# A change to a kernel

A Trainium2 kernel in raw Bass. Each change is traced through the code before it is run; then its result is given, and at the end why.

## The inputs

The reference program's inputs, by name, type and shape:

~~~text
L0_attn_x: float32 [8, 256, 128]
L0_attn_W_q: float32 [128, 128]
L0_attn_W_k: float32 [128, 128]
L0_attn_W_v: float32 [128, 128]
L0_attn_W_o: float32 [128, 128]
L0_ffn_gate_w: float32 [8, 128]
L0_ffn_shared_gate: float32 [256, 128]
L0_ffn_shared_up: float32 [256, 128]
L0_ffn_shared_down: float32 [128, 256]
L0_ffn_r_gate: float32 [8, 256, 128]
L0_ffn_r_up: float32 [8, 256, 128]
L0_ffn_r_down: float32 [8, 128, 256]
~~~

## The kernel

This version passes the check below. Parts that the changes do not touch are left out, as marked.

~~~python
from contextlib import ExitStack
import concourse.bass as bass
from concourse import mybir
from concourse.alu_op_type import AluOpType as ALU
import numpy as np
ACT = mybir.ActivationFunctionType
AX = mybir.AxisListType
F32 = mybir.dt.float32
BF16 = mybir.dt.bfloat16
I32 = mybir.dt.int32
U32 = mybir.dt.uint32
P = 128
D = 128
B, L = 8, 256
H, DH = 16, 8
F = 256
E = 8
N = B * L
TILES = N // P
CHUNK = 4
CHUNKS = TILES // CHUNK
# ... lines 22 to 29 stand in the diff
PIECES = [(0, 2), (2, 4), (4, 8), (8, 12), (12, 14), (14, TILES)]
LOAD_OF = [k for k, (j0, j1) in enumerate(LOADS) for j in range(j0, j1)]
ROW = D + 1
EPS = 1e-5
KROWS = 64
MCOL = 6 * DH
QUADS = H // 4
def build(nc, x_in, wqkv_in, wo_in, wgate_in, shgu_in, shdn_in, rgu_in, rdn_in, tab_in, tabb_in, out):
    ctx = ExitStack()
    with ctx:
        def sb(name, shape, dt):
            return ctx.enter_context(nc.sbuf_tensor(name, shape, dt))
        def sem(name):
            return ctx.enter_context(nc.semaphore(name))
        def sems(name, n):
            return [sem(f"{name}{i}") for i in range(n)]
        x = sb("x", [P, TILES, D], F32)
        wqkv = sb("wqkv", [D, 3 * D], F32)
        wo = sb("wo", [D, D], F32)
        wgate = sb("wgate", [D, E], F32)
# ... lines 50 to 54 left out
        tabb = sb("tabb", [P, TABB_COLS], BF16)
# ... lines 56 to 69 left out
        identb = tabb[:, 0:P]
        upper = tabb[:, P:2 * P]
        onesb = tabb[:, 2 * P:3 * P]
        stats = sb("stats", [P, TILES, 6], F32)
        meanvar = sb("meanvar", [P, TILES, 2], F32)
        rstd = sb("rstd", [P, TILES], F32)
        neghalf = sb("neghalf", [P, TILES], F32)
# ... lines 77 to 82 stand in the diff
        onehot = sb("onehot", [P, TILES, E], F32)
        onehotb = sb("onehotb", [P, TILES, E], BF16)
        tanh_half = sb("tanh_half", [P, TILES], F32)
        score = sb("score", [P, TILES], F32)
        table_use = sb("table_use", [P, 3], F32)
# ... lines 88 to 100 left out
        xs = sb("xs", [P, TILES, ROW], F32)
# ... lines 102 to 110 left out
        yg = xs[:, :, 0:D]
# ... lines 112 to 123 left out
        parts = [sb(f"parts{u}", [P, 2, 2, 2, H // 2, KROWS], BF16) for u in range(2)]
        qkT = [sb(f"qkT{u}", [P, 2, 2, H // 4, L], BF16) for u in range(2)]
        vstage = sb("vstage", [P, 2, 2, D], F32)
        vx = [sb(f"vx{u}", [P, 2, H, 32], F32) for u in range(2)]
        negmax = sb("negmax", [P, 2, 2, H], F32)
        mrem = sb("mrem", [P, 2, H // 2], F32)
# ... lines 130 to 133 left out
        oT = sb("oT", [D, L], F32)
        bank = [ctx.enter_context(nc.psum_tensor(f"bank{i}", [P, 512], F32)) for i in range(8)]
        work, sbank, stbank, pvbank = bank[0:2], bank[2:4], bank[4:7], bank[7]
        gate_bank, up_bank, down_bank, rank_bank = bank[4:6], bank[6:8], bank[1], bank[2]
        gT_bank, gu_bank, hT_bank, ry_bank = bank[4:6], bank[6:8], bank[3], bank[2]
        logits_bank = ((bank[3], bank[7]), (bank[3], bank[0]))
        rank = rank_bank[:, 0:(TILES + 1) * E]
        def logits_of(n, b):
# ... lines 142 to 155 stand in the diff
        expert_ready = sem("expert_ready")
        sg_filled, su_filled, ssilu, sh_ready, sy_filled, sy_added = (sem(n) for n in ("sg_filled", "su_filled", "ssilu", "sh_ready", "sy_filled", "sy_added"))
        xg_loaded = sems("xg_loaded", len(LOADS))
        gT_filled, gT_copied, gu_filled, rsilu, rh_ready = (sem(n) for n in ("gT_filled", "gT_copied", "gu_filled", "rsilu", "rh_ready"))
        hT_filled, hT_copied, ry_filled, ys_ready = (sem(n) for n in ("hT_filled", "hT_copied", "ry_filled", "ys_ready"))
        y_scattered, y_loaded = sems("y_scattered", 2), sems("y_loaded", len(PIECES))
        ffn_added, out_stored = sem("ffn_added"), sem("out_stored")
        dve_step, pool_step = sem("dve_step"), sem("pool_step")
        uses = ["qkv0", "qkv1", "mb", "back", "oT", "wo", "ma", "xT"]
        lag = dict(qkv0=2, qkv1=2, back=-1, mb=0, oT=-1, wo=-1, ma=1, xT=3)
        filled = {n: sem("filled_" + n) for n in uses}
        emptied = {n: sem("emptied_" + n) for n in uses}
        a_stats, a_rstd, a_xn = sem("a_stats"), sem("a_rstd"), sem("a_xn")
        roped, rotated, part1, rem_ready, part2, part3, vx_ready = (sem(n) for n in ("roped", "rotated", "part1", "rem_ready", "part2", "part3", "vx_ready"))
        s_filled, s_reduced, m_split = sem("s_filled"), sem("s_reduced"), sem("m_split")
        qk_turned = [sems(f"qk_turned{half}", 2) for half in range(2)]
        st_filled, exp_done, pv_done, pv_copied = sem("st_filled"), sem("exp_done"), sem("pv_done"), sem("pv_copied")
        o_ready = sem("o_ready")
        first_turned, first_by_act, first_by_dve = (sem(n) for n in ("first_turned", "first_by_act", "first_by_dve"))
        class Steps:
# ... lines 176 to 180 left out
            def link(self, ins):
                ins.then_inc(self.s, 1)
                self.n += 1
                self.eng.wait_ge(self.s, self.n)
        HH = H // 2
        AHEAD = 5
        def part_at(u, t, q, rows):
            return parts[u][:, t, :, q, :, rows]
        def by_half(a_):
            return a_.rearrange("p (f h d) -> p f h d", f=2, d=DH)
        class Turn:
            def __init__(self, i):
                self.i, self.u, self.v = i, i % 2, 1 - i % 2
                has = lambda k: 0 <= i + k < B
                self.e, self.m, self.pr, self.nx, self.nx2, self.f = (has(k) for k in (0, 1, 2, 3, 4, -1))
            def unit(self, n):
                k = n + H - HH + AHEAD
                b, half, k = (self.i + k // H, k % H // HH, k % HH)
                return (b, half, k) if 0 <= b < B else None
            def early(self, late):
                c = self.i - late - (B - CHUNKS)
                return c if 0 <= c < CHUNKS - 1 else None
        def first_turns(t, q):
            rows = qkT[0][:, 0, q, :, t * P:(t + 1) * P]
# ... lines 205 to 210 stand in the diff
            for i in range(-2, B + 1):
                turn(Turn(i))
        def routed(turn):
            for j in range(-1, SLOT_TILES + 1):
                turn(j, j % 2, lambda d, j=j: 0 <= j + d < SLOT_TILES)
        block = ctx.enter_context(nc.Block())
        @block.sync
        def _(sp):
            def turn_rows(b, half, t):
                u, s = b % 2, slice(t * P, (t + 1) * P)
                sp.wait_ge(part3, 2 * b + t + 1)
                if b >= 2:
                    sp.wait_ge(st_filled, H * (b - 2) + HH * (half + 1))
# ... lines 224 to 231 left out
            xv = x_in.rearrange("p (c i d) -> c p i d", i=CHUNK, d=D)
            sp.dma_start(x[:, 0:CHUNK, :], xv[0]).then_inc(x_loaded[0], 16)
            sp.dma_start(tab[:], tab_in).then_inc(tab_loaded, 16)
            sp.dma_start(tabb[:], tabb_in).then_inc(tab_loaded, 16)
            sp.dma_start(wgate[:], wgate_in).then_inc(gate_loaded, 16)
            for c in range(1, CHUNKS):
                sp.dma_start(x[:, c * CHUNK:(c + 1) * CHUNK, :], xv[c]).then_inc(x_loaded[c], 16)
# ... lines 239 to 245 left out
            sp.dma_start(wo[:], wo_in).then_inc(aw_loaded, 16)
            for n in range(2):
                for k, (j0, j1) in enumerate(LOADS):
                    if k == 0:
                        sp.wait_ge(scattered[0], 16 * sum(FIRST[:n + 1]))
                    if j0 == (0, SURE)[n]:
                        sp.wait_ge(scattered[1], 16 * sum(TILES - f for f in FIRST[:n + 1]))
# ... lines 253 to 258 left out
                for k, (i0, i1) in enumerate(PIECES):
                    if i0 == 0:
                        sp.wait_ge(y_scattered[0], 16 * sum(HOME[:n + 1]))
                    if i0 == FIRST[n] and n == 0:
                        attention_rows(range(1))
                    if i0 == FIRST[n]:
                        sp.wait_ge(y_scattered[1], 16 * sum(SLOT_TILES - h for h in HOME[:n + 1]))
                    sp.dma_start(yg[:, i0:i1, :], yv[:, i0:i1, :]).then_inc(y_loaded[k], 16)
                if n == 0:
                    attention_rows(range(1, B))
# ... lines 269 to 274 left out
        def _(pool):
            g = nc.gpsimd
            st = Steps(pool, pool_step)
# ... lines 278 to 280 left out
            def ffn_rstd(n, c):
                pool.wait_ge(ln_stats, n * CHUNKS + c + 1)
                s = slice(c * CHUNK, (c + 1) * CHUNK)
                st.link(g.tensor_scalar_add(rstd[:, s], meanvar[:, s, 1], EPS))
                g.tensor_tensor(rstd[:, s], rstd[:, s], neghalf[:, s], ALU.pow).then_inc(ln_rstd, 1)
            def scatter(n, b, tiles):
                pool.wait_ge(slot_ready, 2 * n + b + 1)
                pool.wait_ge(slots_cleared, 16 * (n + 1))
                first = STEP[n][b].start
                done = sum(STEP[m][b].stop - STEP[m][b].start for m in range(n))
                for i in tiles:
                    pool.wait_ge(xs_ready[b], done + i - first + 1)
                    g.indirect_dma_start(
                        xs_dram, bass.IndirectOffsetOnAxis(ap=slot[:, i:i + 1], axis=0), xs[:, i, :], None,
                        bounds_check=SLOT_TILES * P - 1, oob_is_err=False).then_inc(scattered[b], 16)
            def scatter_results(n):
                for j in range(SLOT_TILES):
                    pool.wait_ge(xg_loaded[LOAD_OF[j]], 16 * (n + 1))
                    pool.wait_ge(ys_ready, n * SLOT_TILES + j + 1)
# ... lines 300 to 306 left out
            for c in range(CHUNKS):
                ffn_rstd(0, c)
            scatter(0, 0, range(FIRST[0]))
            scatter(0, 1, range(FIRST[0], TILES))
# ... lines 311 to 318 left out
            def turn(T, piece=None):
                i, u, v = T.i, T.u, T.v
                def split_max(b, half):
                    w, h0 = b % 2, half * HH
                    pool.wait_ge(s_reduced, H * b + HH * half + HH)
                    m = negmax[:, w, :, h0:h0 + HH]
                    mc = [parts[w][:, :, half, 0, :, MCOL + k] for k in range(3)]
                    st.link(g.tensor_copy(mc[0], m))
                    st.link(g.tensor_tensor(mrem[:], m, mc[0], ALU.subtract))
                    st.link(g.tensor_copy(mc[1], mrem[:]))
# ... lines 329 to 342 left out
                def third(t):
                    pool.wait_ge(part2, 2 * (i + 2) + t + 1)
                    for q, at in ((0, 3), (1, 0)):
                        ins = g.tensor_tensor(
                            part_at(u, t, q, slice(at * DH, (at + 1) * DH)), by_half(rem[:, t, q * D:(q + 1) * D]),
# ... lines 348 to 356 left out
                def inverse_std():
                    pool.wait_ge(a_stats, i + 4)
                    st.link(g.tensor_scalar_add(rstd2[:, v, :], meanvar2[:, v, :, 1], EPS))
                    g.tensor_tensor(rstd2[:, v, :], rstd2[:, v, :], neghalf[:, 0:2], ALU.pow).then_inc(a_rstd, 1)
                def normalise_rows(t):
                    pool.wait_ge(a_rstd, i + 4)
                    g.tensor_scalar(xn2[:, v, t, :], x[:, 2 * (i + 3) + t, :], meanvar2[:, v, t, 0:1], rstd2[:, v, t:t + 1],
                                    ALU.subtract, ALU.mult).then_inc(a_xn, 1)
                def spread_values():
                    pool.wait_ge(emptied["qkv1"], i + 2)
# ... lines 367 to 411 left out
                if T.early(0) is not None:
                    ffn_rstd(1, T.early(0))
            def beside_routed(j):
                if j == 13:
                    turn(Turn(-3), "deviation")
                if j == 15:
# ... lines 418 to 423 stand in the diff
            scatter(1, 1, range(FIRST[1], TILES))
            scatter_results(1)
        @block.scalar
        def _(act):
            a = nc.scalar
            def copy_chunk(n, c):
                act.wait_ge(xT_filled, n * CHUNKS + c + 1)
                a.copy(xnT[:, c * 512:(c + 1) * 512], turned_bank(n, c)[:]).then_inc(xT_copied, 1)
            def tanh(n, b):
                act.wait_ge(top_ready, 2 * n + b + 1)
                a.activation(tanh_half[:, STEP[n][b]], top[:, STEP[n][b]], ACT.Tanh, scale=0.5).then_inc(tanh_ready, 1)
            def scale(n, b, tiles):
                act.wait_ge(score_ready, 2 * n + b + 1)
                for i in tiles:
                    a.activation(xs[:, i, 0:D], xn[:, i, :], ACT.Copy, scale=score[:, i:i + 1]).then_inc(xs_ready[b], 1)
            def silu(n, c):
                act.wait_ge(sg_filled, n * CHUNKS + c + 1)
                if n * CHUNKS + c:
                    act.wait_ge(sh_ready, n * CHUNKS + c)
# ... lines 443 to 445 left out
            def ffn(n):
                if n == 0:
                    copy_chunk(n, 0)
                    copy_chunk(n, 1)
                    tanh(n, 0)
                    copy_chunk(n, 2)
                    copy_chunk(n, 3)
                    scale(n, 0, range(FIRST[0]))
                    tanh(n, 1)
                    silu(n, 0)
                    scale(n, 1, range(FIRST[0], 10))
                    silu(n, 1)
# ... lines 458 to 464 stand in the diff
                    silu(n, 2)
                    scale(n, 1, range(FIRST[1], TILES))
                silu(n, 3)
                r = n * SLOT_TILES
# ... lines 469 to 489 left out
            def attention_turn(T, piece=None):
                i, u, v = T.i, T.u, T.v
                def exponentials(h):
# ... lines 493 to 495 left out
                    a.activation(probs[:, h % 8, :], stbank[st_bank(i, h)][:], ACT.Exp, scale=float(DH) ** -0.5).then_inc(exp_done, 1)
                def copy_queries(name):
                    w, seq, half = (u, i, 1) if name == "mb" else (v, i + 1, 0)
                    act.wait_ge(filled[name], seq + 1)
                    a.copy(qkT[w][:, half, 0].rearrange("p r s -> p (r s)"), work_of(name)[:].bitcast(BF16)).then_inc(emptied[name], 1)
                def part(t, rows, src, into, ready, done):
                    act.wait_ge(ready, 2 * (i + 2) + t + 1)
                    if ready is rotated and i >= 0:
                        act.wait_ge(filled["mb"], i + 1)
                    for q in range(2):
                        part_of = by_half(src[:, t, q * D:(q + 1) * D])
                        dst = part_at(u, t, q, slice(0, MCOL)).rearrange("p f h (s d) -> p f h s d", s=6)[:, :, :, into[q], :]
                        ins = a.copy(dst, part_of.unsqueeze(3).to_broadcast([P, 2, HH, rows, DH]))
                    ins.then_inc(done, 1)
                def copy_turned():
                    act.wait_ge(filled["xT"], i + 4)
                    a.copy(xnT2[:, v, :], work_of("xT")[:, 0:L]).then_inc(emptied["xT"], 1)
                first = lambda t: part(t, 3, rot, (slice(0, 6, 2), slice(1, 4)), rotated, part1)
                second = lambda t: part(t, 2, rem, (slice(1, 6, 4), slice(4, 6)), rem_ready, part2)
                if piece is not None:
                    first(piece)
                    return
                if i == -2:
# ... lines 519 to 521 left out
                    for t in range(2):
                        act.wait_ge(first_turned, t + 1)
                        for q in range(2 - t):
                            to, src = first_turns(t, q)
                            a.copy(to, src).then_inc(first_by_act, 1)
                    return
                for n in range(H):
# ... lines 529 to 535 left out
                    if i == B and n == 4:
                        silu(1, 0)
                    if n == 4 and T.pr:
                        first(0)
                    if n == 6 and T.pr:
                        first(1)
# ... lines 542 to 544 left out
                        second(1)
                    if n == 8 and T.f:
                        act.wait_ge(filled["oT"], i)
                        a.copy(oT[:], work_of("oT")[:, 0:L]).then_inc(emptied["oT"], 1)
                    if n == (10 if i == -1 else 12) and T.m:
# ... lines 550 to 560 stand in the diff
                a.copy(parts[u][:].bitcast(F32).rearrange("p t f q h c -> p (t f q h c)"), zero[:].to_broadcast([P, 2048])).then_inc(buffers_cleared, 1)
            ffn(0)
            attention(attention_turn)
            ffn(1)
        @block.vector
        def _(dve):
            v_ = nc.vector
            st = Steps(dve, dve_step)
            def normalise(o_, x_, mv, r_):
                return v_.tensor_scalar(o_, x_, mv, r_, ALU.subtract, ALU.mult)
            def moments(n, c):
                if n == 0:
                    dve.wait_ge(x_loaded[c], 16)
                else:
                    dve.wait_ge(emptied["wo"], 2 * c + 2)
                for i in range(c * CHUNK, (c + 1) * CHUNK):
                    ins = v_.bn_stats(stats[:, i, :], x[:, i, :])
                st.link(ins)
                for i in range(c * CHUNK, (c + 1) * CHUNK):
                    ins = v_.bn_aggr(meanvar[:, i, :], stats[:, i, :])
                ins.then_inc(ln_stats, 1)
            def normalise_chunk(n, c):
                dve.wait_ge(ln_rstd, n * CHUNKS + c + 1)
                for i in range(c * CHUNK, (c + 1) * CHUNK):
                    ins = normalise(xn[:, i, :], x[:, i, :], meanvar[:, i, 0:1], rstd[:, i:i + 1])
                    ins.then_inc(xn_ready, 1)
            def copy_chunk(n, c):
                dve.wait_ge(xT_filled, n * CHUNKS + c + 1)
                v_.tensor_copy(xnT[:, c * 512:(c + 1) * 512], turned_bank(n, c)[:]).then_inc(xT_copied, 1)
# ... lines 590 to 606 stand in the diff
                v_.tensor_scalar(score[:, s], tanh_half[:, s], 0.5, 0.5, ALU.mult, ALU.add).then_inc(score_ready, 1)
            def place(n, b):
                s = STEP[n][b]
                w = s.stop - s.start
                by_tile = lambda a_: a_.unsqueeze(1).to_broadcast([P, w, E])
# ... lines 612 to 615 left out
                if b == 0:
                    count = ranks[:, FIRST[n], :].unsqueeze(1).unsqueeze(3).to_broadcast([P, 2, E, 16])
                    st.link(v_.tensor_tensor(over[:], count, limits.unsqueeze(2).to_broadcast([P, 2, E, 16]), ALU.is_ge))
                    st.link(v_.tensor_reduce(pages[:, 1:3, :], over[:], AX.X, ALU.add))
                    st.note(v_.tensor_tensor(moved[:, 0, :, E:2 * E], pages_to_start[:, :, E:2 * E], by_e(pages[:, 1, :], E), ALU.mult))
                    st.link(v_.tensor_tensor(moved[:, 1], pages_to_start, by_e(flat(pages[:, 1:3, :]), 2 * E), ALU.mult))
                    st.link(v_.tensor_reduce(starts[:, 1:3, :], moved[:], AX.X, ALU.add))
                    st.note(v_.scalar_tensor_tensor(out=limit[:, 1:3, :], in0=pages[:, 1:3, :], scalar=float(P), in1=starts[:, 1:3, :], op0=ALU.mult, op1=ALU.add))
                else:
                    count = ranks[:, TILES, :].unsqueeze(2).to_broadcast([P, E, 16])
                    st.link(v_.tensor_tensor(over[:, 0], count, limits[:, 1, :].unsqueeze(1).to_broadcast([P, E, 16]), ALU.is_ge))
                    st.link(v_.tensor_reduce(pages[:, 3, :], over[:, 0], AX.X, ALU.add))
                    st.link(v_.tensor_tensor(moved[:, 1], pages_to_start, by_e(flat(pages[:, 2:4, :]), 2 * E), ALU.mult))
                    st.link(v_.tensor_reduce(starts[:, 3, :], moved[:, 1], AX.X, ALU.add))
                    st.note(v_.scalar_tensor_tensor(out=limit[:, 3, :], in0=pages[:, 3, :], scalar=float(P), in1=starts[:, 3, :], op0=ALU.mult, op1=ALU.add))
                lo = 1 + b
                st.note(v_.tensor_tensor(further[:], starts[:, lo + 1, :], starts[:, lo, :], ALU.subtract))
                st.link(v_.tensor_tensor(slot8[:, s, :], ranks[:, s, :], by_tile(starts[:, lo, :]), ALU.add))
                st.link(v_.tensor_tensor(past[:, s, :], slot8[:, s, :], by_tile(limit[:, lo, :]), ALU.is_ge))
                st.link(v_.tensor_tensor(past[:, s, :], past[:, s, :], by_tile(further[:]), ALU.mult))
                st.link(v_.tensor_tensor(slot8[:, s, :], slot8[:, s, :], past[:, s, :], ALU.add))
                st.link(v_.tensor_tensor(slot8[:, s, :], slot8[:, s, :], onehot[:, s, :], ALU.mult))
                st.link(v_.tensor_reduce(slotf[:, s], slot8[:, s, :], AX.X, ALU.add))
                v_.tensor_copy(slot[:, s], slotf[:, s]).then_inc(slot_ready, 1)
            def find_experts(n):
                st.link(v_.tensor_tensor(ended[:], flat_limit.unsqueeze(1).to_broadcast([1, SLOT_TILES, 3 * E]),
                                         tile_row[0:1, :].unsqueeze(2).to_broadcast([1, SLOT_TILES, 3 * E]), ALU.is_le))
                st.link(v_.tensor_reduce(expertf[:], ended[:], AX.X, ALU.add))
                st.link(v_.tensor_copy(expert[:], expertf[:]))
                v_.tensor_scalar(expert[:], expert[:], E - 1, None, ALU.bitwise_and).then_inc(expert_ready, 1)
            flat_limit = limit[0:1, 1:4, :].rearrange("p s e -> p (s e)")
            def shared_hidden(n, c):
                k0 = n * CHUNKS + c
# ... lines 649 to 651 left out
                for k in range(2):
                    dve.wait_ge(su_filled, 2 * k0 + k + 1)
                    ins = v_.tensor_tensor(sh[:, c % 2, k, :], sgate[:, k, :], up_bank[k][:], ALU.mult)
                ins.then_inc(sh_ready, 1)
            def ffn(n):
                def shared_add(c):
                    dve.wait_ge(sy_filled, n * CHUNKS + c + 1)
                    s = slice(c * CHUNK, (c + 1) * CHUNK)
                    xc = x[:, s, :].rearrange("p i d -> p (i d)")
                    v_.scalar_tensor_tensor(out=xc, in0=down_bank[:], scalar=0.5, in1=xc, op0=ALU.mult, op1=ALU.add).then_inc(sy_added, 1)
# ... lines 662 to 678 left out
                else:
                    moments(n, CHUNKS - 1)
                    normalise_chunk(n, CHUNKS - 1)
# ... lines 682 to 693 left out
                def turn(j, u, has):
                    if has(1):
# ... lines 696 to 698 left out
                        v_.tensor_tensor(rh[:, 1 - u, :], rsg[:, 1 - u, :], gu_bank[1 - u][:, F:2 * F], ALU.mult).then_inc(rh_ready, 1)
# ... lines 700 to 708 left out
            def add_experts(n, k):
                i0, i1 = PIECES[k]
                if i0 == 0:
                    dve.wait_ge(sy_added, CHUNKS * (n + 1))
                dve.wait_ge(y_loaded[k], 16 * (n + 1))
                v_.scalar_tensor_tensor(out=x[:, i0:i1, :], in0=yg[:, i0:i1, :], scalar=0.5, in1=x[:, i0:i1, :],
                                        op0=ALU.mult, op1=ALU.add).then_inc(ffn_added, i1 - i0)
            def turn(T, piece=None):
                i, u, v = T.i, T.u, T.v
                def copy_queries(name):
                    w, seq, half = (u, i, 1) if name == "mb" else (v, i + 1, 0)
                    dve.wait_ge(filled[name], seq + 1)
                    v_.tensor_copy(qkT[w][:, half, 0].rearrange("p r s -> p (r s)"), work_of(name)[:].bitcast(BF16)).then_inc(emptied[name], 1)
                def maxima(b, half, k):
                    w, h0 = b % 2, half * HH
                    dve.wait_ge(s_filled, H * b + HH * half + k + 1)
                    v_.tensor_reduce(negmax[:, w, :, h0 + k], sbank[(h0 + k) % 2][:].rearrange("p (t s) -> p t s", t=2),
                                     AX.X, ALU.max, negate=True).then_inc(s_reduced, 1)
                def rope(t):
# ... lines 728 to 743 left out
                    v_.tensor_copy(vstage[:, u, t, :], bk[:, 2 * D:3 * D]).then_inc(emptied[name], 1)
# ... lines 745 to 754 left out
                def divide():
# ... lines 756 to 761 left out
                    for k in range(2):
                        ins = v_.tensor_tensor(ov[:, :, k], bk[:, :, :, k * DH:(k + 1) * DH],
                                               rv[:, :, :, k].unsqueeze(3).to_broadcast([P, 4, 4, DH]), ALU.mult)
                    ins.then_inc(emptied["back"], 1)
# ... lines 766 to 770 left out
                def add_attention():
                    dve.wait_ge(filled["wo"], i)
                    v_.tensor_tensor(tile(2 * (i - 1), 2), work_of("wo")[:, 0:L], tile(2 * (i - 1), 2), ALU.add).then_inc(emptied["wo"], 1)
                def copy_turned():
                    dve.wait_ge(filled["xT"], i + 4)
                    v_.tensor_copy(xnT2[:, v, :], work_of("xT")[:, 0:L]).then_inc(emptied["xT"], 1)
                if piece == "rows":
# ... lines 778 to 795 left out
                def third(t):
                    dve.wait_ge(part2, t + 1)
                    for q, at in ((0, 3), (1, 0)):
                        ins = v_.tensor_tensor(
                            part_at(u, t, q, slice(at * DH, (at + 1) * DH)), by_half(rem[:, t, q * D:(q + 1) * D]),
# ... lines 801 to 820 left out
                def split_first():
                    dve.wait_ge(s_reduced, HH)
                    m = negmax[:, 0, :, 0:HH]
                    mc = [parts[0][:, :, 0, 0, :, MCOL + k] for k in range(3)]
                    st.link(v_.tensor_copy(mc[0], m))
                    st.link(v_.tensor_tensor(mrem[:], m, mc[0], ALU.subtract))
                    st.link(v_.tensor_copy(mc[1], mrem[:]))
                    v_.tensor_tensor(mc[2], mrem[:], mc[1], ALU.subtract).then_inc(m_split, 1)
                if i == -1:
                    rope(0)
                    dve.wait_ge(first_turned, 2)
                    to, src = first_turns(1, 1)
                    v_.tensor_copy(to, src).then_inc(first_by_dve, 1)
                    rope(1)
                for n in range(H):
                    if T.unit(n):
                        maxima(*T.unit(n))
                    if i == 0 and n == 9:
# ... lines 839 to 854 stand in the diff
                        moments(1, T.early(0))
                    if i == -1 and n == 10:
                        split_first()
                        add_experts(0, 2)
# ... lines 859 to 863 left out
                    if n == (4 if i == B else 7) and T.f:
                        divide()
                    if i == B and n == 5:
# ... lines 867 to 875 left out
            def beside_routed(j):
                if j == 15:
                    turn(Turn(-3), "rows")
                if j == 16:
                    turn(Turn(-2), "rows")
# ... lines 881 to 893 left out
            st.note(v_.memset(moved[:, 0, :, 0:E], 0.0))
            st.link(v_.memset(xg[:], 0.0))
# ... lines 896 to 899 left out
            v_.tensor_copy(xs[:, :, D].bitcast(I32), token_no)
# ... lines 901 to 904 left out
        def _(pe):
            t_ = nc.tensor
            def mm(o_, l, r, start=True, stop=True, **k):
                return t_.matmul(o_, l, r, start=start, stop=stop, **k)
            def turn_chunk(n, c):
                pe.wait_ge(xn_ready, (n * CHUNKS + c + 1) * CHUNK)
                if c >= 2:
                    pe.wait_ge(xT_copied, n * CHUNKS + c - 1)
                for i in range(CHUNK):
                    ins = t_.transpose(turned_bank(n, c)[:, i * P:(i + 1) * P], xn[:, c * CHUNK + i, :], ident)
                ins.then_inc(xT_filled, 1)
# ... lines 916 to 928 stand in the diff
                    pe.wait_ge(slot_ready, 2 * n + 1)
                oh = onehotb[:]
                s = STEP[n][b]
                mm(rank[:, s.start * E:s.stop * E], upper, oh[:, s, :].rearrange("p i e -> p (i e)"), start=(b == 0), stop=False, skip_group_check=True)
                for i in range(s.start, s.stop):
                    w = TILES - i
                    ins = mm(rank[:, (i + 1) * E:].rearrange("p (i e) -> p i e", e=E), onesb,
                             oh[:, i:i + 1, :].to_broadcast([P, w, E]), start=False, stop=(i == s.stop - 1), skip_group_check=True)
                ins.then_inc(rank_filled, 1)
            def shared_gate(n, c, halves=range(2)):
                k0 = n * CHUNKS + c
                if k0:
                    pe.wait_ge(ssilu, 2 * k0)
                for k in halves:
                    ins = mm(gate_bank[k][:], shgu[:, k * P:(k + 1) * P], xnT[:, c * 512:(c + 1) * 512])
                if k:
                    ins.then_inc(sg_filled, 1)
            def shared_up(n, c):
                k0 = n * CHUNKS + c
                if k0:
                    pe.wait_ge(sh_ready, k0)
                for k in range(2):
                    mm(up_bank[k][:], shgu[:, F + k * P:F + (k + 1) * P], xnT[:, c * 512:(c + 1) * 512]).then_inc(su_filled, 1)
            def shared_down(n, c):
                k0 = n * CHUNKS + c
# ... lines 954 to 956 left out
                for i in range(CHUNK):
                    for k in range(2):
                        ins = mm(down_bank[:, i * P:(i + 1) * P], sh[:, c % 2, k, i * P:(i + 1) * P], shdn[:, k, :],
                                 start=(k == 0), stop=(k == 1))
                ins.then_inc(sy_filled, 1)
            def ffn(n):
                if n == 0:
                    pe.wait_ge(tab_loaded, 32)
                    turn_chunk(n, 0)
                    logits(n, 0)
                    turn_chunk(n, 1)
                    logits(n, 1)
                    count(n, 0)
                    turn_chunk(n, 2)
                    turn_chunk(n, 3)
                    logits(n, 2)
                    logits(n, 3)
# ... lines 974 to 982 left out
                else:
                    shared_gate(n, 1)
                    shared_up(n, 1)
                    pe.wait_ge(emptied["wo"], B)
                    shared_down(n, 0)
                    turn_chunk(n, CHUNKS - 1)
                    logits(n, CHUNKS - 1)
# ... lines 990 to 1011 left out
                def turn(j, u, has):
# ... lines 1013 to 1017 left out
                    if has(1):
# ... lines 1019 to 1021 left out
                        mm(gu_bank[1 - u][:], xgT[:, 1 - u, :], rgu[:, bass.ds(experts[j + 1] * (2 * F), 2 * F)]).then_inc(gu_filled, 1)
# ... lines 1023 to 1039 left out
                    if n == 0 and j == 18:
                        pe.wait_ge(sy_added, CHUNKS)
# ... lines 1042 to 1048 left out
            def attention_turn(T, piece=None):
                i, u, v = T.i, T.u, T.v
                def work_bank(name):
                    at = uses.index(name)
                    for back in range(2, 3 * len(uses), 2):
                        before_ = uses[(at - back) % len(uses)]
                        seq = i - (back - at + len(uses) - 1) // len(uses) + lag[before_]
                        if 0 <= seq < B:
                            pe.wait_ge(emptied[before_], seq + 1)
                            break
                    return work_of(name)
                def turn_parts(name):
                    w, half = (u, 1) if name == "mb" else (v, 0)
                    to = work_bank(name)[:].bitcast(BF16)
                    for pair in range(4):
                        for t in range(2):
                            at = (2 * pair + t) * P
                            ins = t_.transpose(to[:, at:at + P], parts[w][:, t, half, 0, 2 * pair:2 * pair + 2, :].rearrange("p a c -> p (a c)"), identb)
                    ins.then_inc(filled[name], 1)
                def turn_first(t):
                    pe.wait_ge(part3, t + 1)
                    for q in range(2):
                        to = stbank[t + t * q][:].bitcast(BF16)
                        for pair in range(4):
                            at = (4 * q + pair) * P
                            ins = t_.transpose(to[:, at:at + P], parts[0][:, t, 0, q, 2 * pair:2 * pair + 2, :].rearrange("p a c -> p (a c)"), identb)
                    ins.then_inc(first_turned, 1)
                def turn_parts_ahead():
                    pe.wait_ge(m_split, 2 * (i + 1) + 1)
                    turn_parts("ma")
                def unread_ahead(k):
                    for _ in range(k):
                        mm(pvbank[:, 0:TABB_COLS], onesb, tabb[:])
                def scores(b, half, k):
                    at = H * b + HH * half + k
                    if at == 0:
                        pe.wait_ge(first_by_act, 3)
                        pe.wait_ge(first_by_dve, 1)
                    elif k == 0:
                        pe.wait_ge(qk_turned[half][b % 2], 32 * (b // 2 + (half or b % 2)))
                    if at >= 2:
                        pe.wait_ge(s_reduced, at - 1)
                def score_part(b, half, k, t):
                    rows, at = slice(k % 2 * KROWS, (k % 2 + 1) * KROWS), H * b + HH * half + k
                    ins = mm(sbank[at % 2][:, t * L:(t + 1) * L], qkT[b % 2][rows, half, 0, k // 2, t * P:(t + 1) * P], qkT[b % 2][rows, half, 1, k // 2, :])
                    if t:
                        ins.then_inc(s_filled, 1)
                def scores_t(b, h):
                    if h % HH == 0:
                        pe.wait_ge(emptied[("ma", "mb")[h // HH]], b + 1)
                    if H * b + h >= 3:
                        pe.wait_ge(exp_done, H * b + h - 2)
                def score_t_part(b, h, k):
                    u = b % 2
                    rows, half, r = slice(h % 2 * KROWS, (h % 2 + 1) * KROWS), h // HH, h % HH // 2
                    ins = mm(stbank[st_bank(b, h)][:, k * L:(k + 1) * L], qkT[u][rows, half, 1, r, k * P:(k + 1) * P], qkT[u][rows, half, 0, r, :])
                    if k:
                        ins.then_inc(st_filled, 1)
                def values(b, k):
# ... lines 1108 to 1111 left out
                    pe.wait_ge(exp_done, H * b + 4 * k + 4)
                    f_, s2 = k // 2, k % 2
                    for c in range(2):
                        for g in range(4):
                            h = 4 * k + g
# ... lines 1117 to 1133 stand in the diff
                        pe.wait_ge(emptied["xT"], i + 3)
                    mm(w[:, 0:3 * D], xnT2[:, u, t * P:(t + 1) * P], wqkv[:]).then_inc(filled[f"qkv{t}"], 1)
                def turn_back():
                    w = work_bank("back")
                    pe.wait_ge(pv_copied, i)
# ... lines 1139 to 1141 left out
                def turn_out():
                    w = work_bank("oT")
                    pe.wait_ge(emptied["back"], i)
                    for t in range(2):
                        ins = t_.transpose(w[:, t * P:(t + 1) * P], oatt[:, t, :], ident)
                    ins.then_inc(filled["oT"], 1)
                def project_out():
                    w = work_bank("wo")
                    pe.wait_ge(emptied["oT"], i)
                    for t in range(2):
                        ins = mm(w[:, t * P:(t + 1) * P], oT[:, t * P:(t + 1) * P], wo[:])
                    ins.then_inc(filled["wo"], 1)
# ... lines 1154 to 1159 left out
                if piece == "rows":
# ... lines 1161 to 1175 left out
                for n in range(H):
# ... lines 1177 to 1179 left out
                    if i == -1 and n == 13:
                        unread_ahead(3)
                        turn_parts_ahead()
                        unread_ahead(4)
                        for h in range(3):
# ... lines 1185 to 1191 stand in the diff
                    if own:
                        scores_t(i, n)
                        score_t_part(i, n, 0)
                    if unit:
# ... lines 1196 to 1210 stand in the diff
                        shared_gate(1, 0)
                    if i == B and n == 6:
                        pe.wait_ge(pv_copied, B)
                        shared_up(1, 0)
                    if n == 2 and T.f:
                        values(i - 1, 3)
# ... lines 1217 to 1229 stand in the diff
                    if n == 11 and T.f:
                        project_out()
                    if n == 13 and T.e and T.m:
                        turn_parts_ahead()
# ... lines 1234 to 1242 left out
TABB_COLS = 3 * P
def tables():
# ... lines 1245 to 1255 left out
    tabb = np.concatenate([np.eye(P), np.triu(np.ones((P, P)), 1), np.ones((P, P))], axis=1)
    return np.ascontiguousarray(tab, f), tabb
def kernel(L0_attn_x, L0_attn_W_q, L0_attn_W_k, L0_attn_W_v, L0_attn_W_o, L0_ffn_gate_w, L0_ffn_shared_gate,
# ... lines 1259 to 1262 left out
    tab, tabb = tables()
    cols = lambda *a: np.concatenate([np.transpose(w) for w in a], axis=1)
    two = np.concatenate([np.transpose(L0_ffn_r_gate, (2, 0, 1)), np.transpose(L0_ffn_r_up, (2, 0, 1))], axis=2)
    arrays = {
        "x": np.reshape(np.transpose(np.reshape(L0_attn_x, (TILES, P, D)), (1, 0, 2)), (P, TILES * D)),
        "wqkv": cols(L0_attn_W_q, L0_attn_W_k, L0_attn_W_v),
        "wo": np.transpose(L0_attn_W_o),
        "wgate": np.transpose(L0_ffn_gate_w),
# ... lines 1271 to 1275 left out
        "tabb": tabb.astype(ml_dtypes.bfloat16),
# ... lines 1277 to 1283 left out
    return np.reshape(np.transpose(np.reshape(r.results[0]["out_x"], (P, TILES, D)), (1, 0, 2)), (B, L, D))
~~~

## The check

Each version is built for the chip and then run in the instruction-level simulator with its race detector on. The run must end, and the outputs must be finite and agree with the reference within bounds. A version can fail by a data race, a semaphore race, a deadlock, NaN or inf, wrong values, a read of memory that it has not written, or a refusal by the build. The simulator fills memory that was never written with NaN and refuses most reads of bytes that still belong to an earlier tile.

## Change 1, to the kernel above

~~~diff
--- before.py
+++ after.py
@@ -22,8 +22,8 @@
 SLOT_TILES = TILES + E - 1
 FIRST = (4, 12)
 STEP = [(slice(0, f), slice(f, TILES)) for f in FIRST]
-BEFORE_RSTD = 3
-HELD = 4
+BEFORE_RSTD = 7
+SCALED = 8
 SURE = FIRST[1] - (E - 1)
 LOADS = [(0, 2), (2, SURE), (SURE, 8), (8, 12), (12, 16), (16, 20), (20, SLOT_TILES)]
 HOME = [f + E - 1 for f in FIRST]
@@ -77,6 +77,7 @@
         zero = sb("zero", [P, 1], F32)
         xn = sb("xn", [P, TILES, D], F32)
         xnT = sb("xnT", [D, N], F32)
+        lg = sb("lg", [P, FIRST[1] * E], F32)
         top = sb("top", [P, TILES], F32)
         is_top = sb("is_top", [P, TILES, E], F32)
         first_top = sb("first_top", [P, TILES], F32)
@@ -142,14 +143,14 @@
             s = STEP[n][b]
             return logits_bank[n][b][:, 0:(s.stop - s.start) * E]
         def turned_bank(n, c):
-            return bank[2 * n + c % 2]
+            return bank[c % 2 if n == 0 else c]
         x_loaded = sems("x_loaded", CHUNKS)
         gate_loaded = sem("gate_loaded")
         tab_loaded, shw_loaded, rw_loaded, aw_loaded = (sem(n) for n in ("tab_loaded", "shw_loaded", "rw_loaded", "aw_loaded"))
         consts_set, buffers_cleared, slots_set, slots_cleared = (sem(n) for n in ("consts_set", "buffers_cleared", "slots_set", "slots_cleared"))
         ln_stats, ln_rstd, xn_ready = sem("ln_stats"), sem("ln_rstd"), sem("xn_ready")
         xT_filled, xT_copied = sem("xT_filled"), sem("xT_copied")
-        lg_filled = sem("lg_filled")
+        lg_filled, lg_part, lg_copied = (sem(n) for n in ("lg_filled", "lg_part", "lg_copied"))
         top_ready, tanh_ready, score_ready, onehot_ready = (sem(n) for n in ("top_ready", "tanh_ready", "score_ready", "onehot_ready"))
         rank_filled, slot_ready = sem("rank_filled"), sem("slot_ready")
         xs_ready, scattered = sems("xs_ready", 2), sems("scattered", 2)
@@ -205,6 +206,8 @@
             return rows, stbank[t + t * q][:].bitcast(BF16)[:, q * 512:(q + 1) * 512].rearrange("p (r s) -> p r s", r=4)
         def work_of(name):
             return work[uses.index(name) % 2]
+        def early_logits(c):
+            return (work[1], work[0], bank[3])[c][:, 0:CHUNK * E]
         def st_bank(i, h):
             return (H * i + h) % 3
         def attention(turn):
@@ -418,6 +421,9 @@
                     turn(Turn(-2), "deviation")
             scatter_results(0)
             attention(turn)
+            pool.wait_ge(score_ready, 3)
+            for i in range(SCALED):
+                g.tensor_scalar(xs[:, i, 0:D], xn[:, i, :], score[:, i:i + 1], None, ALU.mult).then_inc(xs_ready[0], 1)
             scatter(1, 0, range(BEFORE_RSTD))
             ffn_rstd(1, CHUNKS - 1)
             scatter(1, 0, range(BEFORE_RSTD, FIRST[1]))
@@ -458,7 +464,6 @@
                     scale(n, 1, range(10, TILES))
                     silu(n, 2)
                 else:
-                    scale(n, 0, range(HELD, FIRST[1]))
                     silu(n, 1)
                     copy_chunk(n, CHUNKS - 1)
                     tanh(n, 1)
@@ -550,11 +555,11 @@
                         copy_queries("ma")
                     if n == 14 and T.nx and i >= 0:
                         copy_turned()
-                    if i == B - 1 and n == 11:
+                    if i == B - 1 and n == 9:
                         tanh(1, 0)
-                    if i == B and n == 0:
+                    if i == B and n == 2:
                         a.activation(table_use[:, 2:3], neghalf[:, 0:1], ACT.Silu)
-                        scale(1, 0, range(HELD))
+                        scale(1, 0, range(SCALED, FIRST[1]))
             act.wait_ge(consts_set, 2)
             a.activation(table_use[:, 0:1], neghalf[:, 0:1], ACT.Silu)
             for u in range(2):
@@ -590,17 +595,25 @@
             def choose(n, b):
                 s = STEP[n][b]
                 w = s.stop - s.start
-                dve.wait_ge(lg_filled, 2 * n + b + 1)
-                lg = logits_of(n, b).rearrange("p (i e) -> p i e", e=E)
+                if (n, b) == (1, 0):
+                    dve.wait_ge(lg_copied, CHUNKS - 1)
+                    rows = lg[:]
+                else:
+                    dve.wait_ge(lg_filled, n + b + 1)
+                    rows = logits_of(n, b)
+                rows = rows.rearrange("p (i e) -> p i e", e=E)
                 lg_all = lambda a_: a_[:, s].unsqueeze(2).to_broadcast([P, w, E])
-                v_.tensor_reduce(top[:, s], lg, AX.X, ALU.max).then_inc(top_ready, 1)
+                v_.tensor_reduce(top[:, s], rows, AX.X, ALU.max).then_inc(top_ready, 1)
                 dve.wait_ge(top_ready, 2 * n + b + 1)
-                st.link(v_.tensor_tensor(is_top[:, s, :], lg, lg_all(top), ALU.is_equal))
+                st.link(v_.tensor_tensor(is_top[:, s, :], rows, lg_all(top), ALU.is_equal))
                 em8 = eminus8.unsqueeze(1).to_broadcast([P, w, E])
                 st.link(v_.tensor_tensor(is_top[:, s, :], is_top[:, s, :], em8, ALU.mult))
                 st.link(v_.tensor_reduce(first_top[:, s], is_top[:, s, :], AX.X, ALU.min))
                 st.link(v_.tensor_tensor(onehot[:, s, :], em8, lg_all(first_top), ALU.is_equal))
                 v_.tensor_copy(onehotb[:, s, :], onehot[:, s, :]).then_inc(onehot_ready, 1)
+            def copy_logits(c):
+                dve.wait_ge(lg_part, c + 1)
+                v_.tensor_copy(lg[:, c * CHUNK * E:(c + 1) * CHUNK * E], early_logits(c)).then_inc(lg_copied, 1)
             def weigh(n, b):
                 s = STEP[n][b]
                 dve.wait_ge(tanh_ready, 2 * n + b + 1)
@@ -839,16 +852,22 @@
                         add_experts(0, 3)
                     if n == 13 and 0 <= i <= 1:
                         add_experts(0, i + 4)
-                    if n == (4 if i == B - 1 else 10) and T.early(1) is not None:
+                    if n == (1 if i == B - 1 else 10) and T.early(1) is not None:
                         normalise_chunk(1, T.early(1))
+                    if i == B - 2 and n == 2:
+                        copy_chunk(1, 0)
+                    if i == B - 2 and n == 4:
+                        copy_logits(0)
+                    if i == B - 1 and n == 0:
+                        copy_chunk(1, 1)
+                    if i == B - 1 and n == 2:
+                        copy_logits(1)
                     if i == B - 1 and n == 4:
-                        copy_chunk(1, 0)
-                        copy_chunk(1, 1)
-                    if i == B - 1 and n == 6:
                         copy_chunk(1, 2)
-                    if i == B - 1 and n == 9:
+                    if i == B - 1 and n == 7:
+                        copy_logits(2)
                         choose(1, 0)
-                    if i == B - 1 and n == 13:
+                    if i == B - 1 and n == 11:
                         weigh(1, 0)
                         place(1, 0)
                     if n == 15 and T.early(0) is not None:
@@ -916,13 +935,19 @@
             def logits(n, c):
                 if n == 0 and c == 0:
                     pe.wait_ge(gate_loaded, 16)
-                pe.wait_ge(xT_copied, n * CHUNKS + c + 1 + (n == 1 and c == 0))
+                pe.wait_ge(xT_copied, n * CHUNKS + c + 1)
                 b = int(c * CHUNK >= FIRST[n])
                 for i in range(c * CHUNK, (c + 1) * CHUNK):
                     at = (i - STEP[n][b].start) * E
                     ins = mm(logits_of(n, b)[:, at:at + E], xnT[:, i * P:(i + 1) * P], wgate[:])
                 if (c + 1) * CHUNK == STEP[n][b].stop:
                     ins.then_inc(lg_filled, 1)
+            def logits_ahead(c):
+                pe.wait_ge(xT_copied, CHUNKS + c + 1)
+                for i in range(CHUNK):
+                    at = (c * CHUNK + i) * P
+                    ins = mm(early_logits(c)[:, i * E:(i + 1) * E], xnT[:, at:at + P], wgate[:])
+                ins.then_inc(lg_part, 1)
             def count(n, b):
                 pe.wait_ge(onehot_ready, 2 * n + b + 1)
                 if b:
@@ -1117,17 +1142,6 @@
                             ins = mm(pvbank[32 * g:32 * g + 32, f_ * L:(f_ + 1) * L], vx[b % 2][:, c, h, :],
                                      probs[:, h % 8, c * L:(c + 1) * L], start=(s2 == 0 and c == 0), stop=(s2 == 1 and c == 1))
                     ins.then_inc(pv_done, 1)
-                def unread(n):
-                    if n < 7:
-                        to = work[1]
-                        pe.wait_ge(emptied["wo"], i - 1)
-                    elif n < 10:
-                        to = bank[2]
-                        pe.wait_ge(xT_copied, CHUNKS + 3)
-                    else:
-                        to = work[0]
-                        pe.wait_ge(emptied["oT"], i)
-                    mm(to[:, 0:TABB_COLS], onesb, tabb[:])
                 def project(t):
                     w = work_bank(f"qkv{t}")
                     if t == 0:
@@ -1185,7 +1199,13 @@
                             scores_t(0, h)
                             score_t_part(0, h, 0)
                             score_t_part(0, h, 1)
-                    own = T.e and (i or n >= 3)
+                    own = T.e and (i or n >= 3) and not (i == B - 1 and n > 3)
+                    if i == B - 1 and n > 3 and n % 2 == 0:
+                        for h in (n, n + 1):
+                            scores_t(i, h)
+                        for k in range(2):
+                            for h in (n, n + 1):
+                                score_t_part(i, h, k)
                     if unit:
                         scores(*unit)
                         score_part(*unit, 0)
@@ -1196,15 +1216,22 @@
                         score_part(*unit, 1)
                     if own:
                         score_t_part(i, n, 1)
-                    if i == B - 1 and n == 4:
-                        for c in range(2):
-                            pe.wait_ge(s_reduced, H * B)
-                            turn_chunk(1, c)
-                    if i == B - 1 and n == 6:
+                    if i == B - 2 and n == 1:
+                        pe.wait_ge(emptied["ma"], B - 1)
+                        turn_chunk(1, 0)
+                    if i == B - 2 and n == 3:
+                        logits_ahead(0)
+                    if i == B - 2 and n == 15:
+                        pe.wait_ge(emptied["wo"], B - 2)
+                        turn_chunk(1, 1)
+                    if i == B - 1 and n == 1:
+                        logits_ahead(1)
+                    if i == B - 1 and n == 3:
+                        pe.wait_ge(s_reduced, H * B)
                         turn_chunk(1, 2)
-                    if i == B - 1 and n in (7, 8, 9):
-                        logits(1, n - 7)
-                    if i == B - 1 and n == 13:
+                    if i == B - 1 and n == 7:
+                        logits_ahead(2)
+                    if i == B - 1 and n == 11:
                         count(1, 0)
                     if i == B and n == 4:
                         pe.wait_ge(exp_done, H * B)
@@ -1217,13 +1244,19 @@
                     if n in (1, 3) and T.pr and i >= 0:
                         project(n // 2)
                     if n == 5 and T.e:
+                        if i >= B - 2:
+                            pe.wait_ge(xT_copied, CHUNKS + 1)
+                        if i == B - 1:
+                            pe.wait_ge(lg_copied, 2)
                         pe.wait_ge(m_split, 2 * i + 2)
                         turn_parts("mb")
                     if n in (6, 10, 14) and T.e:
                         values(i, n // 4 - 1)
-                    if i == B - 1 and n >= 3 and n != 7:
-                        unread(n)
                     if n == (4 if i == B else 7) and T.f:
+                        if i >= B - 2:
+                            pe.wait_ge(lg_copied, 1)
+                        if i == B - 1:
+                            pe.wait_ge(xT_copied, CHUNKS + 2)
                         turn_back()
                     if n == 9 and T.f:
                         turn_out()
~~~

### Trace

1. The diff, in order.
   - `BEFORE_RSTD` goes from 3 to 7. `HELD` goes, and `SCALED = 8` arrives.
   - New SBUF tile `lg`, [128, 96] F32 (384 bytes per partition).
   - `turned_bank(1, c)` becomes `bank[c]`. New semaphores are `lg_part` and `lg_copied`. New `early_logits(c)` maps to bank 1, bank 0 and bank 3.
   - Pool gains eight `tensor_scalar` writes of `xs[:, i, 0:D]`, each incrementing `xs_ready[0]`.
   - Act loses `scale(n, 0, range(HELD, ...))`. `tanh(1, 0)` moves to n=9, and `scale(1, 0, range(8, 12))` runs at i=B, n=2.
   - DVE: `choose` reads `lg` for (1, 0), `copy_logits` is new, and the chunk copies are spread over turns 6 and 7.
   - PE: `logits_ahead` is new, `unread` is removed, score parts are paired in turn 7, and `mb` and `back` get new waits.

2. Bank 0, turn 6. Does `turn_chunk(1, 0)` overwrite live data? It follows `pe.wait_ge(emptied["ma"], B - 1)`, that is 7, which is seq 6 from turn 5. `qkv0` has no turn 6 use, since T.pr means i+2 = 8. The next writer is `mb` at n=5, after `xT_copied >= 5`, which is DVE's `copy_chunk(1, 0)`. This closes.

3. Bank 1, turn 6, n=3: `logits_ahead(0)`. The previous user is `wo` of turn 5, read by DVE's `add_attention`. `moments(1, c)` at DVE n=15 waits for `emptied["wo"]` of its own turn when i=6 (2c+2 = 6), so that add must stand earlier in the DVE turn. The `xT_copied >= 5` wait is met by a DVE instruction of turn 6, later on the same queue, which the Trainium skill's PSUM page calls strict FIFO. `back` then waits for `lg_copied >= 1`, so the logits are read first.

4. Turn 6, n=15, into turn 7. `turn_chunk(1, 1)` into bank 1 waits for `emptied["wo"] >= 6`, the `wo` of that turn. `back` of turn 7 waits for `xT_copied >= 6`, so the copy out precedes it. `logits_ahead(1)` into bank 0 at n=1 follows `scores_t(7, 0)`, which waits for `emptied["ma"] >= 8`; `mb` waits for `lg_copied >= 2`. Both banks are covered.

5. Banks 2 and 3. The unit offset is n+13, so the last score unit is at turn 7, n=2. `turn_chunk(1, 2)` at n=3 waits for `s_reduced >= 128`, so both sbanks are free. `logits_ahead(2)` into bank 3 at n=7 waits for `xT_copied >= 7`, DVE n=4. `count(1, 0)` into bank 2 waits for `onehot_ready >= 3`, after that copy on DVE.

6. Deadlock? DVE waits on PE as follows: turn 6 n=2 on PE n=1, n=4 on PE n=3; turn 7 n=0 on PE turn 6 n=15, n=2 on PE n=1, n=4 on PE n=3, n=7 on PE n=7. PE needs DVE n=2 at turn 6 n=3, DVE n=0 at turn 7 n=1, DVE n=1 (`xn_ready` 28) at n=3, DVE n=2 at n=5, and DVE n=4 at n=7. No cycle shows. The chunk 2 deviation needs Pool's `ffn_rstd(1, 2)` at the end of turn 6; its `split_max` waits visible there need only maxima through turn 6, n=10.

7. The paired scores: n=4 issues heads 4 and 5. `scores_t(7, 5)` waits for `exp_done >= 115`, so heads 0 to 2 are done, and head 5 shares bank (h mod 3) with head 2. Head 8 waits for `emptied["mb"]`, filled at n=5. `values` at n=14 needs heads up to 11, issued at n=10. All are reachable.

8. `lg` and counts. `copy_logits(0..2)` writes columns 0 to 95, and `choose` waits for `lg_copied >= 3`. `lg_filled` gets 2 in ffn 0 and 1 from `logits(1, 3)`, and `choose(1, 1)` waits for 1+1+1 = 3. These agree.

9. Pool's operands for the new scaling: `xs`, `xn` and `score` are SBUF, so Pool may touch them. `pool.wait_ge(score_ready, 3)` comes from `weigh(1, 0)` at DVE turn 7, n=11, after the normalisation of tiles 0 to 7 and after `add_experts(0, ...)` read `yg`, which aliases `xs`. The inputs are ordered.

10. The counter `xs_ready[0]`. Phase 0 adds 4, all from Act. Phase 1 adds 8 from Pool (tiles 0 to 7) and 4 from Act (tiles 8 to 11). `scatter(1, 0, ...)` waits for `done + i - first + 1` with done = 4: tile 0 waits for 5, tile 3 for 8, tile 7 for 12, tile 8 for 13, tile 11 for 16. Can another increment meet these?
   - Act's `scale` waits only for `score_ready >= 3`, then runs at its i=B, n=2. Pool's block waits for the same value. No printed wait puts Act's four increments after Pool's eight, or Pool's after Act's.
   - If Act finishes first, the count is 8 before Pool completes anything, so the waits 5 to 8 for tiles 0 to 3 all pass. For tile 6, 11 can be three from Pool and four from Act, with Pool's tile 6 unfinished.
   - Tile 8's 13 needs at least one Act increment, and tile 11's 16 needs all twelve, so only the Pool tiles' data is exposed.

11. Does Pool's program order close it? The scatter is issued from Pool behind the writes, but the Trainium skill's GPSIMD page warns that completion gates only what waits on the semaphore and that the cores are not held together by instruction order. A DMA's read of `xs[:, i, :]` therefore rests on this wait, which cannot tell the two producers apart. In the old code Act alone incremented this semaphore, so value k meant tile k.

12. Other shared counters: `xT_copied` has DVE add chunks 0 to 2 and Act chunk 3, but chunk 3's transpose follows `xn_ready` 32 from later DVE work, so they are ordered. Only `xs_ready[0]` lacks that.

13. Weighing: the bank moves and wait loops close. The remaining fault is the intermediate waits on `xs_ready[0]`, which unordered increments of two engines can meet; the ambiguity exists on every schedule, while the stale read of `xs` behind it is merely possible. In likely timing Pool may well be first, which would leave values right, but a race detector does not depend on that. The forecast is a semaphore race, with a data race on `xs` as the next candidate.

Verdict before the run: it fails with a semaphore race (chance of passing: 10 in 100).

### Result

The version failed with a semaphore race.

~~~text
SemaphoreRace: Activation (I-1768) increments semaphore 127:xs_ready0 from 12 to 13 and is not ordered after Pool (I-799)'s wait for it >= 5, which can be met by Pool (I-787) (incremented it to 5) and also by this update: on hardware the wait may pass after either.
~~~

## Trying a fix

Step 10 found it: Pool's eight increments and Activation's four share `xs_ready[0]`. I-787 is Pool's raise to 5; I-1768 is Activation's 12 to 13, ordered neither after I-799's wait nor after that increment. Each producer needs its own counter, which keeps the scaling split.

~~~diff
--- before.py
+++ after.py
@@ -154,5 +154,5 @@
         top_ready, tanh_ready, score_ready, onehot_ready = (sem(n) for n in ("top_ready", "tanh_ready", "score_ready", "onehot_ready"))
         rank_filled, slot_ready = sem("rank_filled"), sem("slot_ready")
-        xs_ready, scattered = sems("xs_ready", 2), sems("scattered", 2)
+        xs_ready, scattered = sems("xs_ready", 3), sems("scattered", 2)
         expert_ready = sem("expert_ready")
         sg_filled, su_filled, ssilu, sh_ready, sy_filled, sy_added = (sem(n) for n in ("sg_filled", "su_filled", "ssilu", "sh_ready", "sy_filled", "sy_added"))
@@ -293,5 +293,8 @@
                 done = sum(STEP[m][b].stop - STEP[m][b].start for m in range(n))
                 for i in tiles:
-                    pool.wait_ge(xs_ready[b], done + i - first + 1)
+                    if (n, b) == (1, 0) and i < SCALED:
+                        pool.wait_ge(xs_ready[2], i + 1)
+                    else:
+                        pool.wait_ge(xs_ready[b], done + i - first + 1 - (SCALED if (n, b) == (1, 0) else 0))
                     g.indirect_dma_start(
                         xs_dram, bass.IndirectOffsetOnAxis(ap=slot[:, i:i + 1], axis=0), xs[:, i, :], None,
@@ -424,5 +427,5 @@
             pool.wait_ge(score_ready, 3)
             for i in range(SCALED):
-                g.tensor_scalar(xs[:, i, 0:D], xn[:, i, :], score[:, i:i + 1], None, ALU.mult).then_inc(xs_ready[0], 1)
+                g.tensor_scalar(xs[:, i, 0:D], xn[:, i, :], score[:, i:i + 1], None, ALU.mult).then_inc(xs_ready[2], 1)
             scatter(1, 0, range(BEFORE_RSTD))
             ffn_rstd(1, CHUNKS - 1)
~~~

Pool's tiles 0 to 7 now wait for `xs_ready[2]` at 1 to 8, and Activation's tiles 8 to 11 wait for `xs_ready[0]` at 5 to 8, after the four increments of phase 0. Each counter has one producer in program order, so every value names one tile. The patch costs one more semaphore. The main risk is a second race, in the moved PSUM banks or left-out lines, that the first message hid; the printed waits there appear to close. Chance of passing: 84 in 100.

The patched version passed the check.

The run confirms that separate counters clear the reported race and that no second fault stood behind it in the simulator; the patched version was not run on a chip. This is a cure: each wait of the scatter now counts one producer's increments. It adds no order between Pool's and Activation's scaling and undoes no part of the change; it gives up one more semaphore. The three edits passed together, and no run tested one alone.

## Why change 1 failed

The rule is that an increment which a wait did not count, but by which the wait could also be met, is safe only when it is ordered after the wait or after the increments that the wait counted. The `score_ready` wait that both producers share gives Act's increments neither order.

Before the change the semaphore was raised by Act alone, through `scale`, tile by tile, so its program order protected the intermediate counts.

If Act comes first, the scatter's wait may pass before Pool's write of `xs` has completed, and the GPSIMD page of the Trainium skill lets completion gate only what waits on the instruction's own semaphore; whether a chip would be harmed is not shown here. Not run on a chip.

The trace in hindsight. The forecast was right, by the right cause. Step 10 decided it, and its counts recount correctly: waits 5 to 16, the first four passable by Act alone. Step 11 correctly names Act as the former sole producer, but its "value k meant tile k" is inexact: the wait for tile i was for i + 1 in phase 0 and for i + 5 in phase 1. Step 7's "(h mod 3)" leaves out the `H * i` of `st_bank`: in turn 7 the index is (h + 1) mod 3, and heads 2 and 5 still share a bank. Step 13's "a race detector does not depend on that" is borne out by the message, in whose run Pool came first. Step 6 rested partly on left-out lines of `split_max` calls, and step 3 inferred the place of `add_attention`. The patched version keeps the bank moves and paired scores, so the simulator found no fault there in that version.

To carry over. When part of a loop's work moves to a second engine, check whether both engines now increment one semaphore whose intermediate values stand for particular tiles, and whether anything orders the two.
